# A change to a kernel

A Trainium2 kernel in raw Bass. Each change is traced through the code before it is run; then its result is given, and at the end why.

## The inputs

From the reference program:

~~~python
kernel_name = 'mk_seq_preln_d1_jaxref_r8_61decb'
_drawn_inputs = setup_inputs
def setup_inputs(seed: int=0):
    np.random.seed(seed)
    _w = jnp.asarray
    def _L0_attn_setup():
        import jax, jax.numpy as jnp
        import numpy as np
        import math
        NH, NKV, D = (32, 8, 128)
        def _alibi_slopes(n):
            cp2 = 2 ** math.floor(math.log2(n))
            base = 2.0 ** (-8.0 / cp2)
            slopes = base ** np.arange(1, cp2 + 1, dtype=np.float32)
            if cp2 != n:
                extra_base = 2.0 ** (-4.0 / cp2)
                extra = extra_base ** np.arange(1, 1 + 2 * (n - cp2), 2, dtype=np.float32)
                slopes = np.concatenate([slopes, extra])
            return slopes.astype(np.float32)
        key = jax.random.key(seed)
        k1, k2, k3 = jax.random.split(key, 3)
        B, S, H = (4, 128, 512)
        qkv_out = NH * D + 2 * NKV * D
        return {'hidden_states': jax.random.normal(k1, (B, S, H), jnp.float32) * 0.02, 'w_qkv': jax.random.normal(k2, (H, qkv_out), jnp.float32) * 0.02, 'w_o': jax.random.normal(k3, (NH * D, H), jnp.float32) * 0.02}
    _L0_attn_in = _L0_attn_setup()
    def _L0_ffn_setup():
        import jax, jax.numpy as jnp
        import numpy as np
        IN_F = 512
        OUT_F = 512
        N_CLUSTERS = 64
        THRESHOLD = 0.01
        TEMPERATURE = 0.1
        BATCH, SEQ = (4, 256)
        key = jax.random.key(seed)
        k1, k2, k3, k4, k5 = jax.random.split(key, 5)
        s = 1.0 / np.sqrt(IN_F)
        return {'input': jax.random.normal(k1, (BATCH, SEQ, IN_F), dtype=jnp.float32), 'weight': jax.random.normal(k2, (OUT_F, IN_F), dtype=jnp.float32) * s, 'bias': jax.random.uniform(k3, (OUT_F,), dtype=jnp.float32, minval=-s, maxval=s), 'centroids': jax.random.normal(k4, (N_CLUSTERS, IN_F), dtype=jnp.float32) * s, 'assignments': jax.random.randint(k5, (OUT_F,), 0, N_CLUSTERS, dtype=jnp.int32)}
    _L0_ffn_in = _L0_ffn_setup()
    _d = {'L0_attn_hidden_states': _L0_attn_in['hidden_states'], 'L0_attn_w_qkv': _L0_attn_in['w_qkv'], 'L0_attn_w_o': _L0_attn_in['w_o'], 'L0_ffn_weight': _L0_ffn_in['weight'], 'L0_ffn_bias': _L0_ffn_in['bias'], 'L0_ffn_centroids': _L0_ffn_in['centroids'], 'L0_ffn_assignments': _L0_ffn_in['assignments']}
    _x0 = _d['L0_attn_hidden_states']
    _d['L0_attn_hidden_states'] = jax.random.normal(jax.random.fold_in(jax.random.key(seed), 1), (8, 256, 512), dtype=_x0.dtype)
    del _x0
    return _d
def setup_inputs(seed=0):
    import zlib
    import numpy as np
    out = dict(_drawn_inputs(seed))
    spreads = {}
    factors = {'L0_ffn_bias': 3.354}
    for name, (base, spread) in spreads.items():
        noise = np.random.default_rng([zlib.crc32(name.encode()), seed]).standard_normal(out[name].shape)
        drawn = base * np.exp(spread * noise) if base else spread * noise
        out[name] = jnp.asarray(drawn.astype(out[name].dtype))
    for name, factor in factors.items():
        out[name] = (out[name] * factor).astype(out[name].dtype)
    return out
~~~

## The kernel

This version passes the check below. Parts that the changes do not touch are left out, as marked.

~~~python
from contextlib import ExitStack
import concourse.bass as bass
from concourse import mybir
ALU = mybir.AluOpType
ACT = mybir.ActivationFunctionType
F32 = mybir.dt.float32
F32R = mybir.dt.float32r
BF16 = mybir.dt.bfloat16
I32 = mybir.dt.int32
AX_X = mybir.AxisListType.X
AX_XY = mybir.AxisListType.XY
P = 128
BATCH, SEQ, HID = 8, 256, 512
NH, NKV, D = 32, 8, 128
HPG = NH // NKV
TOK = BATCH * SEQ
TILES = TOK // P
NC = HID // P
UT = 512
QUADS = TOK // UT
TPQ = UT // P
UNITS = NKV * QUADS
QKV_W = (HPG + 2) * D
# ... lines 24 to 27 left out
CLUSTERS = 64
# ... lines 29 to 31 left out
PROJ_OUTS = 6
CHUNKS = 6
PAIRS = 4
# ... lines 35 to 37 left out
BLK = 32
QTILES = 4
def build(nc, x_in, w_qkv, w_o, w_ffn, b_ffn, cents, assign, out):
    ctx = ExitStack()
    with ctx:
        def sem(name):
            return ctx.enter_context(nc.semaphore(name))
        def sb(name, shape, dt, where=ctx):
            return where.enter_context(nc.sbuf_tensor(name, shape, dt))
# ... lines 47 to 65 left out
        raw = sb("raw", [P, 2, QKV_W], F32, att)
        wqkv_hi = sb("wqkv_hi", [P, NC, QKV_W], F32R, att)
        wqkv_lo = sb("wqkv_lo", [P, NC, QKV_W], F32R, att)
        wo_hi = sb("wo_hi", [P, HPG, HID], F32R, att)
        wo_lo = sb("wo_lo", [P, HPG, HID], F32R, att)
# ... lines 71 to 75 left out
        v_lo = sb("v_lo", [P, TPQ, D], F32R, att)
        prob = sb("prob", [P, PROB_TILES, 512], F32, att)
        pT_hi = sb("pT_hi", [P, 2, 512], F32R, att)
        whole = ExitStack()
        ring_whole = sb("ring_whole", [P, RING, 512], F32, whole)
        whole.close()
        ring = sb("ring", [P, RING, 512], F32R, att)
        early = ExitStack()
        early_x = sb("early_x", [P, TPQ, HID], F32, early)
        early.close()
        oT_hi = sb("oT_hi", [P, 3, 512], F32R, att)
        oT_lo = sb("oT_lo", [P, 3, 512], F32R, att)
        bias = sb("bias", [P, HPG, SEQ], F32, att)
        dist = sb("dist", [P, SEQ], F32, att)
# ... lines 90 to 94 left out
        wT_hi, wT_lo = xnT[:, 1, 0], xnT[:, 1, 1]
# ... lines 96 to 100 left out
        w_raw = sb("w_raw", [P, NC, HID], F32, ffn)
        c_raw = sb("c_raw", [P, 2 * NC, CLUSTERS], F32, ffn)
# ... lines 103 to 105 left out
        cT = sb("cT", [P, NC, 2, CLUSTERS], F32R, ffn)
# ... lines 107 to 114 left out
        ps = ctx.enter_context(nc.psum_tensor("ps", [P, 8, 512], F32))
        PJ = (0, 1)
        TR = (2, 3)
# ... lines 118 to 121 left out
        first_loaded = [sem(f"first_loaded{c}") for c in range(NC)]
        first_o_loaded = [sem("first_o_loaded0"), sem("first_o_loaded1")]
        raw_loaded = [sem("raw_loaded0"), sem("raw_loaded1")]
        last_loaded = [sem("last_loaded0"), sem("last_loaded1")]
        assign_loaded = sem("assign_loaded")
        wc_loaded = sem("wc_loaded")
        bias_loaded = sem("bias_loaded")
        stored = sem("stored")
        pool_step = sem("pool_step")
        pool_marks = sem("pool_marks")
        ident_ready = sem("ident_ready")
        dist_sq = sem("dist_sq")
        raw_split = sem("raw_split")
# ... lines 135 to 140 left out
        qkv_mm = sem("qkv_mm")
# ... lines 142 to 154 left out
        pT_hi_done = sem("pT_hi_done")
# ... lines 156 to 162 stand in the diff
        dve_step = sem("dve_step")
# ... lines 164 to 171 left out
        ln_lo_done = sem("ln_lo_done")
# ... lines 173 to 180 left out
        oT_lo_done = sem("oT_lo_done")
# ... lines 182 to 190 left out
        v_out = sem("v_out")
# ... lines 192 to 198 stand in the diff
        last_step = sem("last_step")
# ... lines 200 to 203 left out
        def first_raw(c):
            at = (QUADS - 1) * TPQ * HID + (c - 2) * QKV_W
            return raw[:, c, :] if c < 2 else acc[:, at:at + QKV_W]
# ... lines 207 to 243 left out
        def is_first(u):
            return isinstance(u, int) and u == 0
        def is_second(u):
            return isinstance(u, int) and u == 1
# ... lines 248 to 254 stand in the diff
        STORES = ((0, 4), (4, 4), (8, 4), (12, 2), (14, 1))
        def rows(q, j=0, n=TPQ):
            return bass.ds(q * (TPQ * HID) + j * HID, n * HID)
# ... lines 258 to 269 left out
        def head_slices(e):
            b, part = e // 3, e % 3
# ... lines 272 to 276 left out
        def chunk_of(c):
            b, part = c // 3, c % 3
# ... lines 279 to 300 left out
        def by_tail(u, c):
            return isinstance(u, int) and u == UNITS and c >= 3
        def ln_tile(L, j):
            if stats_by_act(L):
                return early_x[:, j, :]
            if j < PROB_TILES:
                return prob[:, j, :]
            if isinstance(L, int) and L == 0:
                return vT[:]
            if isinstance(L, int) and L >= 6:
                return bias[:, 2 * (L - 6):2 * (L - 6) + 2, :].rearrange("p h k -> p (h k)")
            return prob[:, 0, :]
# ... lines 313 to 323 stand in the diff
            for t in range(TPQ):
                sp.dma_start(acc[:, t * HID:(t + 1) * HID], x_in[t * P:(t + 1) * P, :]).then_inc(tile_loaded[t], 16)
# ... lines 326 to 332 left out
            for h in range(2):
                sp.wait_ge(raw_split, h + 1)
                load_o(0, h)
            sp.wait_ge(raw_split, NC)
            load_x(3)
            def turn_out(v, c):
                sp.wait_ge(p_turned, v * CHUNKS + c + 1)
                sp.dma_start(turned[c], whole_slot(c)).then_inc(p_out[c], 16)
            def turn_in(v, c):
                sp.wait_ge(p_out[c], v * 16 + 16)
                sp.dma_start(whole_slot(c).rearrange("p (i x) -> p i x", i=P // BLK),
                             turned[c].rearrange("(i r) (j x) -> (r j) i x", i=P // BLK, j=P // BLK)).then_inc(p_in[c], 16)
            def scores_out(v, b):
                sp.wait_ge(keys_turned, v * 2 + b + 1)
                sp.dma_start(turned_s[b], score_tile(b)).then_inc(s_out[b], 16)
            def scores_in(v, b):
                sp.wait_ge(s_out[b], v * 16 + 16)
# ... lines 350 to 364 left out
            def turn_second(v):
# ... lines 366 to 369 left out
                turn_out(v, 5)
# ... lines 371 to 380 stand in the diff
                turn_second(v)
# ... lines 382 to 390 left out
            def turn_v(v):
                sp.wait_ge(v_turned, v + 1)
                sp.dma_start(turned_v, vT[:]).then_inc(v_out, 16)
                sp.wait_ge(v_out, v * 16 + 16)
# ... lines 395 to 408 left out
            for h in range(2, HPG):
                sp.wait_ge(raw_split, NC + h - 1)
# ... lines 411 to 435 left out
            sp.dma_start(assigned[:].bitcast(I32),
                         assign.rearrange("(a n) -> a n", a=1).broadcast_to([CLUSTERS, HID])).then_inc(assign_loaded, 16)
            sp.wait_ge(raw_split, 2 * NC * NKV)
            sp.dma_start(bias_bc[:], b_ffn.rearrange("(a n) -> a n", a=1).broadcast_to([P, HID])).then_inc(bias_loaded, 16)
# ... lines 440 to 442 left out
            last = UNITS - 1
# ... lines 444 to 454 left out
            for t, n in STORES:
                sp.wait_ge(final, t + n)
                sp.dma_start(out[t * P:(t + n) * P, :].rearrange("(t p) d -> p t d", p=P),
                             acc[:, t * HID:(t + n) * HID].rearrange("p (t d) -> p t d", t=n)).then_inc(stored, 16)
            for half in range(2):
                cols = slice(half * (HID // 2), (half + 1) * (HID // 2))
                sp.wait_ge(final, TILES + half)
                sp.dma_start(out[(TILES - 1) * P:, cols], acc[:, (TILES - 1) * HID + cols.start:(TILES - 1) * HID + cols.stop]).then_inc(stored, 16)
            sp.wait_ge(stored, 16 * (len(STORES) + 2))
        @block.gpsimd
        def _(pool):
            pool.sem_inc(pT_lo_done, CHUNKS)
            pool.memset(ident[:], 0.0).then_inc(pool_step, 1)
# ... lines 468 to 470 left out
            pool.iota(dist[:], [[-1, SEQ]], base=P, channel_multiplier=1,
                      allow_small_or_imprecise_dtypes=True).then_inc(pool_step, 1)
            pool.wait_ge(pool_step, 2)
            pool.affine_select(out=ident[:], in_=ident[:], compare_op=ALU.not_equal, fill=1.0, base=0,
                               pattern=[[-1, P]], channel_multiplier=1).then_inc(ident_ready, 1)
# ... lines 476 to 492 stand in the diff
                pool.wait_ge(raw_split, g * (2 * NC) + n + 1)
                if n + 2 < 2 * NC:
                    load_o(g, n + 2 - NC)
                else:
                    load_qkv(g + 1, n + 2 - 2 * NC)
            def split_qkv(g):
                for c in range(NC):
                    if c == 2:
# ... lines 501 to 516 stand in the diff
                                   ALU.subtract).then_inc(pT_lo_done, 1)
            def sum_scores(u, b):
                pool.wait_ge(s_in[b], u * 16 + 16)
                pool.wait_ge(bias_ready, group_count(u))
                by_head = score_tile(b).rearrange("p (i h c) -> p h i c", i=P // BLK, h=HPG)
# ... lines 522 to 528 left out
            def v_lo_part(u):
                pool.wait_ge(v_hi_done, u + 1)
                pool.tensor_tensor(v_lo[:].rearrange("p t (a e) -> p a t e", a=P // BLK),
                                   vT[:].rearrange("p (a t e) -> p a t e", a=P // BLK, t=TPQ),
                                   v_hi[:].rearrange("p t (a e) -> p a t e", a=P // BLK).bitcast(F32),
                                   ALU.subtract).then_inc(v_lo_done, 1)
# ... lines 535 to 540 left out
            def group(g, last):
# ... lines 542 to 544 left out
                pool.sem_inc(pool_marks, 1)
                pool.tensor_scalar(bias[:], bias[:], ALIBI_BASE ** HPG, 1.0, ALU.mult, ALU.mult).then_inc(bias_ready, 1)
                load_after(g, 2)
                load_after(g, 3)
                for c in range(3, CHUNKS):
                    pT_lo_part(u, c)
                v_lo_part(u)
                sum_scores(u, 0)
                pool.wait_ge(wo_mm, g * (4 * QUADS) + 4)
                split_o(g, 0)
# ... lines 555 to 565 stand in the diff
                pT_lo_part(u + 1, 5)
                if not last:
                    load_after(g, 2 * NC - 2)
# ... lines 569 to 574 stand in the diff
                    for c in range(3, CHUNKS):
                        pT_lo_part(u + 3, c)
                    pool.wait_ge(qkv_mm, (g + 1) * (PROJ_OUTS * QUADS))
                    split_qkv(g + 1)
            SETUP = 2 - NC
# ... lines 580 to 583 left out
            pool.wait_ge(raw_split, NC - 1)
            pool.wait_ge(w_last_lo, 1)
            pool.sem_inc(raw_split, 1)
# ... lines 587 to 596 left out
            pool.wait_ge(dist_sq, 3 + HPG)
            pool.sem_inc(bias_ready, 1)
# ... lines 599 to 604 left out
            pool.wait_ge(raw_split, 2 * NC)
            pool.sem_inc(wo_ready, 1)
# ... lines 607 to 617 left out
            pool.wait_ge(qkv_mm, PROJ_OUTS * QUADS)
# ... lines 619 to 622 left out
            def with_bias(p, j):
                at = rows(p, j, 1)
                if p < 2:
                    pool.wait_ge(hits_done, p + 1)
                    pool.tensor_scalar(selected[:, at], bias_bc[:], selects(p)[:, j:j + 1], 1.0, ALU.mult,
                                       ALU.mult).then_inc(bias_scaled, 1)
# ... lines 629 to 633 left out
            plain_body(UNITS - 1)
            with_bias(1, 0)
            with_bias(1, 1)
# ... lines 637 to 644 stand in the diff
                    with_bias(p, j)
        @block.scalar
        def _(act):
            act.sem_inc(pT_hi_done, CHUNKS)
            act.sem_inc(oT_hi_done, QTILES)
            act.sem_inc(cl_exp_done, 1)
# ... lines 651 to 658 left out
            def ln_squares(L):
                act.wait_ge(sums_done, 1)
                act.activation(negmean[:], sums[:], ACT.Copy, scale=-1.0 / HID).then_inc(means_done, 1)
                act.wait_ge(means_done, 1)
                for j in range(TPQ):
                    ins = act.activation(ring_whole[:, j, :], acc[:, rows(L, j, 1)], ACT.Square, bias=negmean[:, j:j + 1],
                                         accum_out=squares[:, j:j + 1])
# ... lines 666 to 671 stand in the diff
                act.wait_ge(qkv_mm, u * PROJ_OUTS + i + 1)
                src = ps[:, proj_bank(u, i), :]
                if i == 0:
                    ins = act.activation(kT[:, :, 0, :], src.rearrange("p (t k) -> p t k", t=TPQ), ACT.Copy)
# ... lines 676 to 678 left out
            def pT_hi_part(u, c):
                act.wait_ge(pv_mm, u * CHUNKS + c - 1)
                if by_tail(u, c):
                    act.wait_ge(tail_pT_mm, c - 2)
                    source = ps[:, TR[c % 2], :]
                else:
                    act.wait_ge(p_in[c], u * 16)
                    source = whole_slot(c)
                act.activation(pT_hi[:, c % 2, :], source, ACT.Copy).then_inc(pT_hi_done, 1)
            def oT_hi_part(u, k):
                act.wait_ge(pv_mm, u * CHUNKS + LAST_CHUNK[k] + 1)
                act.activation(oT_view(u, oT_hi, k), pv_view(u, k), ACT.Copy).then_inc(oT_hi_done, 1)
# ... lines 691 to 696 left out
            def normalise(u, pair):
                act.wait_ge(rinv_done, u * PAIRS + pair + 1)
                b = pair // 2
                last = isinstance(u, int) and u == UNITS - 1 and pair == PAIRS - 1
# ... lines 701 to 707 left out
            def v_hi_part(u):
                act.wait_ge(v_in, u * 16 + (16 + 16 * (P // BLK) if isinstance(u, int) and u == UNITS - 1 else 16))
# ... lines 710 to 791 left out
            def second_unit(u):
# ... lines 793 to 810 left out
                oT_hi_part(u, 3)
# ... lines 812 to 814 left out
                normalise(u, 0)
# ... lines 816 to 822 stand in the diff
            ln_root(0)
# ... lines 824 to 832 left out
            second_unit(1)
# ... lines 834 to 845 stand in the diff
            exps(u - 1, 3)
            exps(u - 1, 4)
# ... lines 848 to 858 stand in the diff
            oT_hi_part(u, 2)
            ln_root(6)
            oT_hi_part(u, 3)
# ... lines 862 to 873 left out
        def _(dve):
# ... lines 875 to 879 left out
            dve.sem_inc(oT_lo_done, QTILES)
            dve.sem_inc(added, QTILES)
# ... lines 882 to 885 left out
            def ln_var(L):
                if stats_by_act(L):
                    dve.wait_ge(squares_done, 1)
                    dve.tensor_scalar(rs[:, 0, :], squares[:], 1.0 / HID, LN_EPS, ALU.mult, ALU.add).then_inc(var_ready, 1)
                    return
                dve.wait_ge(ln_step, ln_base(L) + 1)
                dve.sem_inc(dve_marks, 1)
# ... lines 893 to 909 left out
            def ln_apply(L, j, quad, u=None):
# ... lines 911 to 920 left out
                if stats_by_act(L):
                    dve.tensor_scalar(ln_tile(L, j), acc[:, rows(quad, j, 1)], negmean[:, j:j + 1], rs[:, 5, j:j + 1],
                                      ALU.add, ALU.mult).then_inc(ln_ready, 1)
                else:
                    dve.tensor_scalar(ln_tile(L, j), acc[:, rows(quad, j, 1)], meanvar[:, j, 0:1], rs[:, 5, j:j + 1],
# ... lines 926 to 931 stand in the diff
                dve.wait_ge(qkv_hi_done, u * (PROJ_OUTS - 1) + i + 1)
                src = ps[:, proj_bank(u, i), :]
                if i == 0:
                    ins = dve.tensor_tensor(kT[:, :, 1, :], src.rearrange("p (t k) -> p t k", t=TPQ),
                                            kT[:, :, 0, :].bitcast(F32), ALU.subtract)
# ... lines 937 to 940 left out
            def turn_v(u):
                dve.wait_ge(qkv_mm, u * PROJ_OUTS + PROJ_OUTS)
                dve.wait_ge(v_lo_done, u)
                dve.wait_ge(p_turned, u * CHUNKS)
                dve.transpose(vT[:].rearrange("p (b t e) -> p t b e", b=P // BLK, t=TPQ),
                              ps[:, proj_bank(u, PROJ_OUTS - 1), :].rearrange("p (t b c) -> p t b c", t=TPQ, b=P // BLK)).then_inc(v_turned, 1)
            def turn_scores(u, b):
# ... lines 948 to 953 left out
                dve.transpose(score_tile(b).rearrange("p (j h c) -> p h j c", h=HPG, c=BLK),
                              ps[:, score_bank(u, 3 * b), :].rearrange("p (h r j) -> p h j r", h=HPG, j=P // BLK)).then_inc(keys_turned, 1)
            def turn(v, c):
# ... lines 957 to 964 left out
                if qt == 0:
                    source = score_tile(b).rearrange("p (j h c) -> p h j c", j=P // BLK, h=HPG)
                else:
                    source = prob[:, 1:3, :].rearrange("p t (e k) -> p (t e) k", e=2)[:, :, kt * P:(kt + 1) * P]
                    source = source.rearrange("p h (j c) -> p h j c", c=BLK)
                dve.transpose(whole_slot(c).rearrange("p (j h c) -> p h j c", h=HPG, c=BLK), source).then_inc(p_turned, 1)
            def tail_pT_lo_part(c):
                dve.wait_ge(pT_hi_done, UNITS * CHUNKS + c + 1)
                dve.wait_ge(pv_mm, UNITS * CHUNKS + (1 if c == CHUNKS - 1 else c - CHUNKS + 1))
                dve.tensor_tensor(ring_slot(c), ps[:, TR[c % 2], :], pT_hi[:, c % 2, :].bitcast(F32),
                                  ALU.subtract).then_inc(tail_pT_lo, 1)
            def oT_lo_part(u, k):
                dve.wait_ge(oT_hi_done, u * QTILES + k + 1)
                dve.tensor_tensor(oT_view(u, oT_lo, k), pv_view(u, k), oT_view(u, oT_hi, k).bitcast(F32),
                                  ALU.subtract).then_inc(oT_lo_done, 1)
# ... lines 980 to 983 left out
            def add_bias(u, e):
                b, part = e // 3, e % 3
# ... lines 986 to 991 left out
                dve.wait_ge(s_mm, u * BIASED + 3 * b + part + 2)
                dve.sem_inc(dve_marks, 1)
# ... lines 994 to 1009 left out
            def cluster_bias(p):
# ... lines 1011 to 1014 left out
                dve.tensor_scalar(cl_bias[:], cl_nmax[:], INV_TEMP, None, ALU.mult).then_inc(cl_max_done, 1)
            def cluster_hits(p):
# ... lines 1017 to 1019 left out
                for j in range(TPQ):
# ... lines 1021 to 1026 stand in the diff
                                  cl_exp[:].rearrange("p (t c) -> p c t", c=CLUSTERS), AX_X, ALU.max).then_inc(ffn_step, 1)
                ffn_wait(p, 4)
                dve.sem_inc(hits_done, 1)
            def last_max():
# ... lines 1031 to 1037 left out
                dve.tensor_scalar(cl_bias[:], cl_nmax[:], INV_TEMP, None, ALU.mult).then_inc(cl_max_done, 1)
            def last_cluster_hits():
                dve.wait_ge(cl_exp_done, QUADS + 1)
                dve.tensor_scalar(cl_rinv[:], cl_sum[:], THRESHOLD, None, ALU.mult).then_inc(last_step, 1)
# ... lines 1042 to 1049 left out
                dve.sem_inc(hits_done, 1)
            def dense_part(p, quad, j):
# ... lines 1052 to 1054 left out
                dve.scalar_tensor_tensor(selected[:, at], ps[:, dense_bank(p, j), :], selects(p)[:, j:j + 1], selected[:, at],
                                         ALU.mult, ALU.add).then_inc(dense_out, 1)
            def body(u, proj, attn, L=None, quad=None, source=None, p=None, lag=2):
                for i in range(PROJ_OUTS + lag - 2):
# ... lines 1059 to 1078 left out
                    if attn:
# ... lines 1080 to 1085 left out
                        if i - lag in (1, 2):
                            oT_lo_part(u, i - lag - 1)
                    if L is not None and attn:
                        if i == 1:
                            ln_scale(L)
                            ln_apply(L, 0, source, u)
# ... lines 1092 to 1101 stand in the diff
                            ln_stats_of(L, source, 1)
                        elif i == 1:
                            ln_stats_of(L, source, 2)
                            ln_stats_of(L, source, 3)
# ... lines 1106 to 1117 left out
                if is_first(u):
# ... lines 1119 to 1136 left out
                    ln_lo(2, 0, 2)
                    ln_lo(2, 1, 2)
                    turn(u, 2)
# ... lines 1140 to 1149 stand in the diff
                    add_bias(u, 0)
                    add_bias(u, 1)
                    invert_sums(u, 0)
                add_out(u, 1)
                if p is not None:
                    cluster_bias(p)
                    if p == 1:
# ... lines 1157 to 1162 stand in the diff
                    add_bias(u, 1)
                if p == 0:
                    dense_part(p, source, 1)
                if p is not None:
# ... lines 1167 to 1217 left out
            dve.sem_inc(dense_out, TPQ)
# ... lines 1219 to 1228 left out
            dve.tensor_tensor(wqkv_lo[:, NC - 1, :], first_raw(NC - 1), wqkv_hi[:, NC - 1, :].bitcast(F32),
                              ALU.subtract).then_inc(w_last_lo, 1)
# ... lines 1231 to 1234 left out
            dve.tensor_scalar(dist[:], bias[:, 3, :], -0.5, None, ALU.mult).then_inc(dist_ready, 1)
# ... lines 1236 to 1238 left out
            second_unit(1)
# ... lines 1240 to 1250 stand in the diff
            dve.tensor_scalar(onehot[:], assigned[:], cluster_id[:], None, ALU.is_equal).then_inc(onehot_ready, 1)
            dve.wait_ge(bias_loaded, 16)
            body(UNITS - 2, True, True, 4, 0, 0, 0)
            body(UNITS - 1, True, True, 5, 0, 1, 1)
            u = UNITS
# ... lines 1256 to 1264 left out
            dve.wait_ge(added, u * QTILES)
# ... lines 1266 to 1275 stand in the diff
            tail_pT_lo_part(4)
            ln_var(6)
            tail_pT_lo_part(5)
            oT_lo_part(u, 2)
# ... lines 1280 to 1298 left out
            for j in range(TPQ):
# ... lines 1300 to 1305 stand in the diff
            dve.wait_ge(sel_mm, 2)
# ... lines 1307 to 1320 left out
            for half in range(2):
# ... lines 1322 to 1325 left out
                dve.scalar_tensor_tensor(selected[:, at], ps[:, (PV[1], TR[0])[half], cols], selects(3)[:, 3:4], selected[:, at],
                                         ALU.mult, ALU.add).then_inc(dense_out, 1)
# ... lines 1328 to 1330 left out
        def _(pe):
# ... lines 1332 to 1339 left out
            pe.sem_inc(pv_mm, CHUNKS)
            pe.sem_inc(wo_mm, QTILES)
# ... lines 1342 to 1346 left out
            def ln_transpose(L, j):
                pe.wait_ge(ln_ready, L * TPQ + j + 1)
                if stats_by_act(L):
                    if j == 0:
                        pe.wait_ge(scores_biased, 2)
                    elif j >= 2:
                        pe.wait_ge(ln_lo_done, L * TPQ + j - 1)
                elif not own_banks(L) and j == TPQ - 1:
                    pe.wait_ge(ln_lo_done, L * TPQ + 1)
                for c in range(NC):
                    ins = pe.transpose(ps[:, ln_bank(L, j), c * P:(c + 1) * P], ln_tile(L, j)[:, c * P:(c + 1) * P], ident[:])
                ins.then_inc(ln_mm, 1)
            def project_first():
# ... lines 1360 to 1373 left out
                for i in range(2):
                    for c in range(NC):
                        if i == 0:
# ... lines 1377 to 1393 stand in the diff
                for h in range(HPG):
                    col = (h % 2) * SEQ + kt * P
                    source = prob[:, 1 + h // 2, col:col + P] if qt else prob[:, 0, h * P:(h + 1) * P]
                    ins = pe.transpose(ps[:, TR[c % 2], h * P:(h + 1) * P], source, ident[:])
# ... lines 1398 to 1469 left out
            def dense(p, j, chunks=range(NC)):
                at = slice(j * P, (j + 1) * P)
                n = p * TPQ + j
                if 0 in chunks and n < FFN_TAIL:
                    pe.wait_ge(dense_out, n + 3)
                elif 0 in chunks and p == QUADS - 1 and j < 2:
                    pe.wait_ge(dense_out, n + 1)
                x_hi, x_lo = ffn_x(p)
                for c in chunks:
                    term = ((x_hi[:, c, at], x_lo[:, c, at]), (wT_hi[:, c, :], wT_lo[:, c, :]))
                    ins = three_pass(ps[:, dense_bank(p, j), :], [term], c == 0, c == NC - 1)
                if NC - 1 in chunks:
                    ins.then_inc(dense_mm, 1)
            def body(u, proj, attn, L=None, p=None, lag=2):
                for i in range(PROJ_OUTS + lag - 2):
                    if proj and i < PROJ_OUTS:
# ... lines 1486 to 1488 left out
                        elif i > 2:
                            pe.wait_ge(qk_lo_done, 4 if is_first(u) and i == PROJ_OUTS - 1 else u * 5 + i - 2)
                        if not is_first(u) or i > 1:
                            project(u, i)
                        elif i == 0:
                            project_first()
                    if attn:
# ... lines 1496 to 1508 stand in the diff
                if attn:
# ... lines 1510 to 1560 left out
            def second_unit(u):
                project(u, 0)
                ln_transpose(2, 0)
                ln_transpose(2, 1)
                project(u, 1)
                pe.wait_ge(keys_turned, 1)
                project(u, 2)
# ... lines 1568 to 1574 stand in the diff
                pe.wait_ge(keys_turned, 2)
# ... lines 1576 to 1584 stand in the diff
                pe.wait_ge(qk_lo_done, u * 5 + 5)
# ... lines 1586 to 1665 left out
            pe.wait_ge(last_ready, 1)
# ... lines 1667 to 1676 stand in the diff
            dense(3, 1)
            dense(3, 2)
# ... lines 1679 to 1682 left out
def kernel(**inputs):
# ... lines 1684 to 1688 left out
    for name in _INS:
# ... lines 1690 to 1695 stand in the diff
        args.append(nc.dram_tensor(f"in_{name}", a.shape, mybir.dt.from_np(a.dtype), kind="ExternalInput").ap())
    args.append(nc.dram_tensor("out", [TOK, HID], F32, kind="ExternalOutput").ap())
# ... lines 1698 to 1700 left out
~~~

## The check

Each version is built for the chip and then run in the instruction-level simulator with its race detector on. The run must end, and the outputs must be finite and agree with the reference within bounds. A version can fail by a data race, a semaphore race, a deadlock, NaN or inf, wrong values, a read of memory that it has not written, or a refusal by the build. The simulator fills memory that was never written with NaN and refuses most reads of bytes that still belong to an earlier tile.

## Change 1, to the kernel above

~~~diff
--- before.py
+++ after.py
@@ -156,7 +156,6 @@
         oT_hi_done = sem("oT_hi_done")
         exp_done = sem("exp_done")
         v_hi_done = sem("v_hi_done")
-        wT_hi_done = sem("wT_hi_done")
         logitT_copied = sem("logitT_copied")
         cl_exp_done = sem("cl_exp_done")
         low_copied = sem("low_copied")
@@ -192,7 +191,7 @@
         v_in = sem("v_in")
         v_lo_done = sem("v_lo_done")
         added = sem("added")
-        wT_lo_done = sem("wT_lo_done")
+        wT_done = sem("wT_done")
         cl_max_done = sem("cl_max_done")
         hits_done = sem("hits_done")
         dense_out = sem("dense_out")
@@ -248,7 +247,7 @@
         def ln_tiles_at(u, i):
             if u < 2:
                 return {4: (0, 1), 5: (2, 3)}.get(i, ())
-            return {3: (0,), 4: (1, 2), 5: (3,)}.get(i, ())
+            return {4: (0, 1, 2), 5: (3,)}.get(i, ())
         def score_bank(u, i):
             return FIRST_SC[i] if is_first(u) else SC[i % 2]
         MASK_BANK = PJ[1]
@@ -313,11 +312,7 @@
         @block.sync
         def _(sp):
             def load_qkv(g, c):
-                rows = w_qkv[c * P:(c + 1) * P, :]
-                slot, done = first_raw(c), first_loaded[c]
-                sp.dma_start(slot[:, 0:HPG * D], rows[:, bass.ds(g * (HPG * D), HPG * D)]).then_inc(done, 16)
-                sp.dma_start(slot[:, HPG * D:HPG * D + D], rows[:, bass.ds(g * D + NH * D, D)]).then_inc(done, 16)
-                sp.dma_start(slot[:, HPG * D + D:QKV_W], rows[:, bass.ds(g * D + (NH + NKV) * D, D)]).then_inc(done, 16)
+                sp.dma_start(first_raw(c), w_qkv[bass.ds(g * HID + c * P, P), :]).then_inc(first_loaded[c], 16)
             def load_o(g, h):
                 rows = w_o[bass.ds(g * (HPG * D) + h * D, D), :]
                 sp.dma_start(raw[:, h % 2, 0:HID], rows).then_inc(first_o_loaded[h % 2], 16)
@@ -371,10 +366,7 @@
                 turn_in(v, 5)
             def last_qkv(g, c):
                 sp.wait_ge(raw_split, g * (2 * NC) + c - 1)
-                rows = w_qkv[c * P:(c + 1) * P, :]
-                kv = rows[:, NH * D:].rearrange("p (a n) -> p a n", a=2)[:, :, bass.ds(g * D, D)]
-                sp.dma_start(raw[:, c % 2, 0:HPG * D], rows[:, bass.ds(g * (HPG * D), HPG * D)]).then_inc(last_loaded[c % 2], 16)
-                sp.dma_start(raw[:, c % 2, HPG * D:QKV_W].rearrange("p (a n) -> p a n", a=2), kv).then_inc(last_loaded[c % 2], 16)
+                sp.dma_start(raw[:, c % 2, :], w_qkv[bass.ds(g * HID + c * P, P), :]).then_inc(last_loaded[c % 2], 16)
             def unit(v):
                 turn_v(v)
                 turn_first(v)
@@ -476,17 +468,31 @@
             pool.tensor_scalar(dist[:], dist[:], 1.0, None, ALU.max).then_inc(dist_sq, 1)
             pool.wait_ge(ident_ready, 1)
             pool.tensor_tensor(fold[:], ident[:, 0:CLUSTERS], ident[:, CLUSTERS:P], ALU.add).then_inc(ffn_consts, 1)
+            def split_hi(source, hi):
+                pool.sem_inc(pool_marks, 1)
+                pool.tensor_scalar(hi, source, 1.0, 1.0, ALU.mult, ALU.mult).then_inc(pool_step, 1)
+            def split_lo(source, hi, lo, count):
+                if count is not None:
+                    pool.wait_ge(pool_step, count)
+                else:
+                    pool.sem_inc(pool_marks, 1)
+                pool.tensor_tensor(lo, source, hi.bitcast(F32), ALU.subtract).then_inc(raw_split, 1)
             def split(source, hi, lo, count):
-                pool.sem_inc(pool_marks, 1)
                 if count is not None:
-                    pool.tensor_scalar(hi, source, 1.0, 1.0, ALU.mult, ALU.mult).then_inc(pool_step, 1)
-                    pool.wait_ge(pool_step, count)
-                pool.tensor_tensor(lo, source, hi.bitcast(F32), ALU.subtract).then_inc(raw_split, 1)
+                    split_hi(source, hi)
+                split_lo(source, hi, lo, count)
+            def split_dense(c):
+                pool.wait_ge(wc_loaded, 32)
+                pool.wait_ge(qkv_mm, PROJ_OUTS * (UNITS - 2))
+                if c < NC:
+                    source, hi, lo = w_raw[:, c, :], wT_hi[:, c, :], wT_lo[:, c, :]
+                else:
+                    source, hi, lo = c_raw[:, 0:NC, :], cT[:, :, 0, :], cT[:, :, 1, :]
+                split_hi(source, hi)
+                pool.wait_ge(pool_step, 2 * NC * NKV + SETUP + c + 1)
+                pool.tensor_tensor(lo, source, hi.bitcast(F32), ALU.subtract).then_inc(wT_done, 1)
             def load_qkv(g, c):
-                rows = w_qkv[c * P:(c + 1) * P, :]
-                kv = rows[:, NH * D:].rearrange("p (a n) -> p a n", a=2)[:, :, bass.ds(g * D, D)]
-                pool.dma_start(raw[:, c % 2, 0:HPG * D], rows[:, bass.ds(g * (HPG * D), HPG * D)]).then_inc(raw_loaded[c % 2], 16)
-                pool.dma_start(raw[:, c % 2, HPG * D:QKV_W].rearrange("p (a n) -> p a n", a=2), kv).then_inc(raw_loaded[c % 2], 16)
+                pool.dma_start(raw[:, c % 2, :], w_qkv[bass.ds(g * HID + c * P, P), :]).then_inc(raw_loaded[c % 2], 16)
             def load_o(g, h):
                 pool.dma_start(raw[:, h % 2, 0:HID], w_o[bass.ds(g * (HPG * D) + h * D, D), :]).then_inc(raw_loaded[h % 2], 16)
             def load_after(g, n):
@@ -501,16 +507,21 @@
                         v_lo_part(g * QUADS - 1)
                         sum_scores(g * QUADS - 1, 0)
                     if c < 2:
-                        pool.wait_ge(raw_loaded[c % 2], g * 64 - 32)
+                        pool.wait_ge(raw_loaded[c % 2], g * 48 - 32)
                     else:
-                        pool.wait_ge(last_loaded[c % 2], g * 32)
+                        pool.wait_ge(last_loaded[c % 2], g * 16)
                     split(raw[:, c % 2, :], wqkv_hi[:, c, :], wqkv_lo[:, c, :], g * (2 * NC) + SETUP + c + 1)
-            def split_o(g, h):
-                if isinstance(g, int) and g == 0:
+            def split_o(g, h, part=None):
+                if part == 1:
+                    pass
+                elif isinstance(g, int) and g == 0:
                     pool.wait_ge(first_o_loaded[h % 2], 16 * (h // 2 + 1))
                 else:
-                    pool.wait_ge(raw_loaded[h % 2], g * 64 - 32 + 16 * (h // 2 + 1))
-                split(raw[:, h % 2, 0:HID], wo_hi[:, h, :], wo_lo[:, h, :], g * (2 * NC) + SETUP + NC + h + 1)
+                    pool.wait_ge(raw_loaded[h % 2], g * 48 - 32 + 16 * (h // 2 + 1))
+                if part != 1:
+                    split_hi(raw[:, h % 2, 0:HID], wo_hi[:, h, :])
+                if part != 0:
+                    split_lo(raw[:, h % 2, 0:HID], wo_hi[:, h, :], wo_lo[:, h, :], g * (2 * NC) + SETUP + NC + h + 1)
             def pT_lo_part(u, c):
                 pool.wait_ge(pT_hi_done, u * CHUNKS + c + 1)
                 pool.tensor_tensor(ring_slot(c), whole_slot(c), pT_hi[:, c % 2, :].bitcast(F32),
@@ -555,11 +566,14 @@
                 load_after(g, NC)
                 pT_lo_part(u + 1, 0)
                 sum_scores(u, 1)
-                for h in range(1, HPG):
-                    pT_lo_part(u + 1, h)
-                    split_o(g, h)
-                    if h == 1:
-                        load_after(g, NC + 1)
+                pT_lo_part(u + 1, 1)
+                split_o(g, 1)
+                load_after(g, NC + 1)
+                pT_lo_part(u + 1, 2)
+                split_o(g, 2)
+                split_o(g, 3, 0)
+                pT_lo_part(u + 1, 3)
+                split_o(g, 3, 1)
                 pool.wait_ge(raw_split, g * (2 * NC) + 2 * NC)
                 pool.sem_inc(wo_ready, 1)
                 pT_lo_part(u + 1, 4)
@@ -569,6 +583,9 @@
                     load_after(g, 2 * NC - 1)
                 v_lo_part(u + 1)
                 sum_scores(u + 1, 0)
+                if last:
+                    for c in range(NC + 1):
+                        split_dense(c)
                 plain_body(u + 2)
                 if not last:
                     pT_lo_first(u + 3)
@@ -637,8 +654,8 @@
             pT_lo_part(UNITS, 0)
             pT_lo_part(UNITS, 1)
             sum_scores(UNITS - 1, 1)
+            pT_lo_part(UNITS, 2)
             with_bias(1, 2)
-            pT_lo_part(UNITS, 2)
             with_bias(1, 3)
             for p in range(2, QUADS):
                 for j in range(TPQ):
@@ -666,6 +683,8 @@
                 ins.then_inc(squares_done, 1)
             def ln_hi(L, j, quad):
                 act.wait_ge(ln_mm, L * TPQ + j + 1)
+                if isinstance(L, int) and L == QUADS and j == 0:
+                    act.wait_ge(wT_done, NC + 1)
                 act.activation(ln_part(quad, 0, j), ps[:, ln_bank(L, j), :].rearrange("p (c t) -> p c t", c=NC),
                                ACT.Copy).then_inc(ln_hi_done, 1)
             def proj_hi(u, i):
@@ -816,7 +835,7 @@
                 exps(u, 2)
                 normalise(u, 1)
             def first_w_hi(c):
-                act.wait_ge(first_loaded[c], 48)
+                act.wait_ge(first_loaded[c], 16)
                 act.activation(wqkv_hi[:, c, :], first_raw(c), ACT.Copy).then_inc(w_hi_done, 1)
             act.wait_ge(dist_sq, 1)
             act.activation(bias[:, 0, :], dist[:], ACT.Sqrt).then_inc(dist_sqrt, 1)
@@ -834,12 +853,6 @@
             body(2, True, True, 3, 3)
             with act.Fori(QUADS - 1, UNITS - 2) as u:
                 body(u, True, True)
-            act.wait_ge(wc_loaded, 32)
-            act.wait_ge(qkv_mm, PROJ_OUTS * (UNITS - 2))
-            for c in range(NC):
-                act.activation(wT_hi[:, c, :], w_raw[:, c, :], ACT.Copy).then_inc(wT_hi_done, 1)
-            act.wait_ge(raw_split, 2 * NC * NKV)
-            act.activation(cT[:, :, 0, :], c_raw[:, 0:NC, :], ACT.Copy).then_inc(wT_hi_done, 1)
             body(UNITS - 2, True, True, 4, 0, 0)
             body(UNITS - 1, True, True, 5, 0, 1)
             u = UNITS
@@ -848,11 +861,11 @@
             pT_hi_part(u, 0)
             pT_hi_part(u, 1)
             normalise(u - 1, 2)
+            pT_hi_part(u, 2)
             exps(u - 1, 5)
-            pT_hi_part(u, 2)
+            pT_hi_part(u, 3)
+            oT_hi_part(u, 0)
             normalise(u - 1, 3)
-            oT_hi_part(u, 0)
-            pT_hi_part(u, 3)
             oT_hi_part(u, 1)
             pT_hi_part(u, 4)
             pT_hi_part(u, 5)
@@ -926,6 +939,8 @@
                                       ALU.subtract, ALU.mult).then_inc(ln_ready, 1)
             def ln_lo(L, j, quad):
                 dve.wait_ge(ln_hi_done, L * TPQ + j + 1)
+                if isinstance(L, int) and L == QUADS and j == 0:
+                    dve.wait_ge(wT_done, NC + 1)
                 dve.tensor_tensor(ln_part(quad, 1, j), ps[:, ln_bank(L, j), :].rearrange("p (c t) -> p c t", c=NC),
                                   ln_part(quad, 0, j).bitcast(F32), ALU.subtract).then_inc(ln_lo_done, 1)
             def proj_lo(u, i):
@@ -1021,6 +1036,7 @@
                     e = cl_exp[:, j * CLUSTERS:(j + 1) * CLUSTERS]
                     ins = dve.tensor_scalar(e, e, cl_rinv[:, j:j + 1], THRESHOLD, ALU.mult, ALU.is_gt)
                 ins.then_inc(ffn_step, 1)
+            def cluster_any(p):
                 ffn_wait(p, 3)
                 dve.tensor_reduce(selects(p), cl_exp[:].rearrange("p (t c) -> p t c", t=TPQ), AX_X, ALU.max)
                 dve.tensor_reduce(quad_hits[:, bass.ds(p * CLUSTERS, CLUSTERS)],
@@ -1092,10 +1108,12 @@
                         elif i == 2:
                             ln_apply(L, 1, source, u)
                             ln_apply(L, 2, source, u)
-                        elif i == 3:
+                        elif i == 4:
                             ln_apply(L, 3, source, u)
-                        for j in ln_tiles_at(u, i - 1):
-                            ln_lo(L, j, quad)
+                            ln_lo(L, 0, quad)
+                        elif i == 5:
+                            ln_lo(L, 1, quad)
+                            ln_lo(L, 2, quad)
                     elif L is not None:
                         if i == 0:
                             ln_stats_of(L, source, 0)
@@ -1140,10 +1158,10 @@
                     ln_apply(2, 3, 2)
                     proj_lo(u + 1, 2)
                     return
+                if L is not None:
+                    ln_lo(L, 3, quad)
                 add_out(u, 0)
                 turn_scores(u, 0)
-                if L is not None:
-                    ln_lo(L, 3, quad)
                 oT_lo_part(u, 2)
                 oT_lo_part(u, 3)
                 if p is None:
@@ -1157,6 +1175,7 @@
                         add_bias(u, 0)
                         add_bias(u, 1)
                     cluster_hits(p)
+                    cluster_any(p)
                 if p == 0:
                     dense_part(p, source, 0)
                     add_bias(u, 0)
@@ -1240,11 +1259,6 @@
             body(2, True, True, 3, 3, 3)
             with dve.Fori(QUADS - 1, UNITS - 2) as u:
                 body(u, True, True)
-            for c in range(NC):
-                dve.wait_ge(wT_hi_done, c + 1)
-                dve.tensor_tensor(wT_lo[:, c, :], w_raw[:, c, :], wT_hi[:, c, :].bitcast(F32), ALU.subtract).then_inc(wT_lo_done, 1)
-            dve.wait_ge(wT_hi_done, NC + 1)
-            dve.tensor_tensor(cT[:, :, 1, :], c_raw[:, 0:NC, :], cT[:, :, 0, :].bitcast(F32), ALU.subtract).then_inc(wT_lo_done, 1)
             dve.wait_ge(ffn_consts, 3)
             dve.wait_ge(assign_loaded, 16)
             step(dve.tensor_copy(assigned[:], assigned[:].bitcast(I32)))
@@ -1266,10 +1280,10 @@
             ln_stats_of(6, 2, 0)
             invert_sums(u - 1, 3)
             ln_stats_of(6, 2, 1)
+            tail_pT_lo_part(3)
+            oT_lo_part(u, 0)
             dense_part(1, 1, 2)
             ln_stats_of(6, 2, 2)
-            oT_lo_part(u, 0)
-            tail_pT_lo_part(3)
             ln_stats_of(6, 2, 3)
             oT_lo_part(u, 1)
             dense_part(1, 1, 3)
@@ -1300,6 +1314,7 @@
                 ln_lo(7, j, LAST)
             cluster_hits(2)
             last_max()
+            cluster_any(2)
             last_cluster_hits()
             dve.wait_ge(sel_mm, 1)
             dve.tensor_scalar(cluster_sel[:], ps[0:CLUSTERS, PV[0], 0:P], 0.0, None, ALU.is_gt).then_inc(csel_ready, 1)
@@ -1377,17 +1392,18 @@
                             pe.wait_ge(*((raw_split, c + 1) if c < NC - 1 else (w_last_lo, 1)))
                         ins = one(i, c, wqkv_lo, x_hi, stop=c == NC - 1)
                     ins.then_inc(qkv_mm, 1)
-            def project(u, i):
+            def project(u, i, chunks=range(NC)):
                 col = HPG * D if i == 0 else (HPG + 1) * D if i == PROJ_OUTS - 1 else (i - 1) * D
                 flat = xnT[:].rearrange("p q s c t -> p (q s c t)")
                 at = [quad_of(u) * (2 * NC * UT) + n * UT for n in range(2 * NC)]
                 terms = [((wqkv_hi[:, c, col:col + D], wqkv_lo[:, c, col:col + D]),
                           (flat[:, bass.ds(at[c], UT)], flat[:, bass.ds(at[NC + c], UT)])) for c in range(NC)]
-                for c in range(NC):
+                for c in chunks:
                     if i == 0:
                         pe.wait_ge(raw_split, (u >> 2) * (2 * NC) + c + 1)
                     ins = three_pass(ps[:, proj_bank(u, i), :], terms[c:c + 1], c == 0, c == NC - 1)
-                ins.then_inc(qkv_mm, 1)
+                if NC - 1 in chunks:
+                    ins.then_inc(qkv_mm, 1)
             def transpose_probs(u, c):
                 b, qt, kt = chunk_of(c)
                 pe.wait_ge(probs_ready, u * PAIRS - PAIRS + pair_of(c) + 1)
@@ -1496,13 +1512,13 @@
                         if i == 1:
                             pe.wait_ge(v_lo_done, u)
                         if i == 1 and p is not None:
-                            pe.wait_ge(wT_lo_done, NC + 1)
+                            pe.wait_ge(wT_done, NC + 1)
                             pe.wait_ge(cl_exp_done, p + 1)
                             pe.wait_ge(dense_out, p * TPQ + TPQ)
                         if lag <= i < CHUNKS - 2 + lag:
                             apply_v(u, i - lag)
                     if L is not None:
-                        if attn and i == 3:
+                        if attn and i == 4:
                             pe.wait_ge(scores_biased, u * BIASED - 1)
                         for j in ln_tiles_at(u, i):
                             ln_transpose(L, j)
@@ -1568,7 +1584,6 @@
                 pe.wait_ge(qk_lo_done, u * 5 + 1)
                 project(u, 3)
                 ln_transpose(2, 2)
-                ln_transpose(2, 3)
                 pe.wait_ge(qk_lo_done, u * 5 + 2)
                 project(u, 4)
                 pe.wait_ge(v_lo_done, u)
@@ -1576,9 +1591,11 @@
                 pe.wait_ge(scores_biased, 4)
                 apply_v(u, 0)
                 pe.wait_ge(qk_lo_done, u * 5 + 3)
-                project(u, 5)
+                project(u, 5, (0, 1, 2))
                 apply_v(u, 1)
+                project(u, 5, (3,))
                 apply_v(u, 2)
+                ln_transpose(2, 3)
                 pe.wait_ge(qk_lo_done, u * 5 + 4)
                 pe.wait_ge(wo_ready, 1)
                 project_out(u, 0)
@@ -1667,10 +1684,11 @@
             for j in range(TPQ):
                 ins = pe.matmul(any_hits, last_hits[:, j * CLUSTERS:(j + 1) * CLUSTERS], ones[:], start=False, stop=j == TPQ - 1)
             ins.then_inc(sel_mm, 1)
+            dense(2, 2, (2,))
             pe.wait_ge(csel_ready, 1)
             pe.wait_ge(onehot_ready, 1)
             pe.matmul(ps[:, MASK_BANK, :], cluster_sel[:], onehot[:], start=True, stop=True).then_inc(sel_mm, 1)
-            dense(2, 2, (2, 3))
+            dense(2, 2, (3,))
             pe.wait_ge(cl_exp_done, QUADS)
             dense(2, 3)
             dense(3, 0)
@@ -1690,6 +1708,12 @@
         a = np.ascontiguousarray(inputs[name])
         if name == 'L0_attn_hidden_states':
             a = a.reshape(TOK, HID)
+        elif name == 'L0_attn_w_qkv':
+            kv = NH * D
+            a = np.ascontiguousarray(np.stack([np.concatenate([a[:, g * HPG * D:(g + 1) * HPG * D],
+                                                               a[:, kv + g * D:kv + (g + 1) * D],
+                                                               a[:, kv + (NKV + g) * D:kv + (NKV + g + 1) * D]], axis=1)
+                                               for g in range(NKV)]).reshape(NKV * HID, QKV_W))
         elif name in ('L0_ffn_weight', 'L0_ffn_centroids'):
             a = np.ascontiguousarray(a.T)
         arrays[f"in_{name}"] = a
~~~

### Trace

1. Hunks in order.
- Semaphores: `wT_hi_done` and `wT_lo_done` become one, `wT_done`.
- `ln_tiles_at`: for u>=2, tile 0 moves from i=3 to i=4.
- Weight loads: one DMA per chunk from a regrouped `w_qkv`; counts on `first_loaded`, `last_loaded`, `raw_loaded` change.
- Pool: `split` is cut in two; `split_dense` is new and writes `wT_hi/lo` (xnT quad 1) and `cT`; `split_o(g,3)` straddles a `pT_lo_part`; there is a tail swap.
- Act: waits in `ln_hi` and `first_w_hi`, dense splits removed, tail order.
- DVE: wait in `ln_lo`, `cluster_any` cut out, `ln_apply(3)` and `ln_lo` moved, dense splits removed, tail order.
- PE: `project` by chunks, `wT_done` wait, `scores_biased` wait moved to i=4, `ln_transpose(2, 3)` later, dense(2,2) split in two.
- Host: `w_qkv` becomes [8*512, 768].

2. Host layout. Group g stacks q columns g*512..+512, k columns 4096+g*128, and v columns 4096+(8+g)*128: 768 columns, 512 rows. The DMA takes rows g*512+c*128, 128 of them, into `raw[:, c % 2, :]` of width 768. The old three-piece load gave the same columns in the same order. At g=7, c=3 the rows are 3968..4095, the last ones. In bounds.

3. Load counts. `first_loaded[c]` receives 16 and `first_w_hi` waits 16. `last_loaded` gets 16 per slot per group, and the wait is g*16. `raw_loaded` per slot: the qkv load for g=1 gives 16 (wait 48-32=16); o loads give 32 and 48 (waits 48-32+16=32, then 48); the qkv load for g=2 gives 64 (wait 96-32=64). All agree, and each wait names the full total, so no partial DMA count can meet it.

4. `pool_step`. Memset and iota give 2. Group 0 adds only the four `split_o`: its first wait is 0-2+4+0+1=3, correct. Groups 1 to 7 add 8 each, total 2+4+56=62. `split_dense(0)` waits 64-2+0+1=63 and c=4 waits 67, each met only by its own hi part. `split_o(g, 3, 0)` increments, and part 1 later waits for that value; the `pT_lo_part` between them uses another semaphore. The Pool read-after-write wait that the Trainium skill's GPSIMD page asks for across cores is kept here, though the partitions are the same anyway.

5. `split_o(g,3,0)` source. It waits for `raw_loaded[1]` 48g. `load_after(g, NC + 1)` issued that load after raw_split 8g+6, that is after `split_o(g,1)`. For g=0, SP loads h=3 after raw_split NC+2=6. No cycle.

6. Are the dense operands free? `wT_hi` is xnT quad 1. The last unit with quad 1 is 29, and qkv_mm>=180 covers units 0..29. `w_raw` and `c_raw` are covered by wc_loaded 32. The removed Act wait raw_split 64 guarded `cT`; Pool has passed `pool.wait_ge(raw_split, g * (2 * NC) + 2 * NC)` = 64 in group 7 before `split_dense`. Operands are all SBUF, hence legal for Pool; shapes are [P,512] and [P,4,64].

7. What did the removed blocks order besides this? Act's qkv_mm 180 wait preceded `ln_hi(4,0)`, which overwrites xnT quad 0. The new `act.wait_ge(wT_done, NC + 1)` and its DVE twin bring it back through Pool. DVE's `onehot` write had raw_split 64 behind it through `wT_hi_done`. Its immediate printed wait is assign_loaded, which SP issues before its own raw_split wait. Could it now land too early? Body 29 on DVE does `add_out(u, 0)` on the output projection of unit 28, which uses the last group's `wo`; Pool raises `wo_ready` after raw_split 64. The PE wait for that group is left out, but that dependency is what `wo_ready` carries, so the order remains.

8. Can `wT_done` deadlock body 30? PE waits for it at i==1, just after `pe.wait_ge(v_lo_done, u)`. Pool reaches `split_dense` after `v_lo_part(29)`, already needed there, and `sum_scores(29,0)`. That one needs `turn_scores(29,0)` from the end of DVE body 29 and the SP round trip, before any unit 29 probability is turned. Neither needs PE past i=1 of body 30. wc_loaded was formerly awaited before body 30. Closed.

9. LN schedule, u=2, 30, 31, lag 2, so i=0..5. DVE applies tile 0 at i=1 and tiles 1, 2 at i=2. PE transposes 0, 1, 2 at i=4, after `scores_biased`. The old order already left 0, 1, 2 without bank waits between them. DVE at i=4 does `ln_apply(3)`, which reuses `prob[:, 0, :]` when the prob tiles are exhausted; PE frees it at i=4. It then does `ln_lo(0)`, and PE's i=5 transpose of tile 3 waits for ln_lo_done L*4+1. `ln_apply(3)` precedes `ln_lo(0)`, so ln_ready arrives. `ln_lo` 0 at i=4 and 1, 2 at i=5 equal the old `ln_tiles_at(u, i - 1)` placement. `ln_lo(3)` now precedes `turn_scores`; Act's position for `ln_hi(3)` is left out.

10. `second_unit`. `ln_transpose(2, 3)` follows `apply_v(u, 2)` and waits for ln_lo_done 8+3-1=10. If Act did `ln_hi(2,3)` before `pT_hi_part(1,2)`, a cycle would exist; those Act lines are left out. Project 5 in chunks (0,1,2), then (3): start at c=0, stop at c=3, and only chunk 3 raises `qkv_mm`. `apply_v` between them targets a PV bank, so the `first_mm` rule of the Trainium skill's PSUM page leaves the open group alone.

11. `cluster_any(2)` after `last_max`. It reads `cl_exp`, while `last_max` has already raised `cl_max_done`, which lets Act's last exp start. If that exp writes `cl_exp`, there is a race. Its output and any further wait are left out; the last quad has its own `last_hits`, `last_step` and functions, so a separate target is possible. It stays open. For p=0 and 1 the two halves are adjacent, as before.

12. Tail, u=32. Act's `pT_hi_part(u,3)` needs tail_pT_mm 1, whose probabilities would come from pair 2; `normalise(u-1,2)` is earlier. It also needs pv_mm 194, from `apply_v` 0 and 1. `pT_hi_part(u,2)` needs 193 and its turned chunk. `exps(u-1,5)` feeds `invert_sums(3)`, then `normalise(3)`, and chunks 4 and 5 come later. DVE's `tail_pT_lo_part(3)` waits for that Act step, and Pool's `pT_lo_part(UNITS,2)` follows Act's earlier chunk 2. No printed cycle. Dense(2,2) chunk 2 before `csel_ready` keeps its order and its single `dense_mm`.

13. Weighing. No printed line gives a certain fault. The riskiest new accesses are the dense splits, closed by qkv_mm 180, Pool's own raw_split 64 and `wT_done` NC+1. The open risks are the `cl_exp` read after `last_max` (a race) and, below it, the hidden Act order around `ln_hi(2,3)`. The forecast is that the version passes, with the race as the main alternative.

Verdict before the run: it passes the check (chance of passing: 69 in 100).

### Result

The version failed with a data race.

~~~text
RaceCondition: Single-core race (core 0)
READ(early_x) without proper synchronization with prior op WRITE(oT_lo) which is DVE instruction #98, but this READ is only synchronized with DVE instructions through #93.
Prior Instruction I-2221 : DVE TensorTensor wait:S[oT_hi_done]>=5 out=[dt.float32r@oT_lo_set:[[1536, 128], [1, 512]]] in=[dt.float32@ps_set+2048:[[4096, 128], [32, 4], [128, 4], [1, 32]], dt.float32@oT_hi_set:[[1536, 128], [1, 512]]] op=AluOpType.subtract  update:S[oT_lo_done]++1
Current Instruction I-3455 :  PE Matmult wait:S[ln_lo_done]>=10 out=[dt.float32@ps_set+1024:[[4096, 128], [1, 128]]] in=[dt.float32@ident_set:[[128, 128], [1, 128]], dt.float32@early_x_set+1536:[[2048, 128], [1, 128]]] start_tensor_calc=True stop_tensor_calc=True is_transpose=True tile_size=(128, 128) tile_position=(0, 0) 
~~~

## Trying a fix

The message says PE reads `early_x` from element 1536 (tile 3) with no order against DVE's earlier write of `oT_lo`, elements 0 to 511. `early.close()` frees `early_x` before `oT_hi` and `oT_lo` are placed: `oT_hi` takes its 1536 first elements, so tile 3 shares bytes with the start of `oT_lo`. The write waits for `oT_hi_done` 5, unit 1's `oT_hi_part(u, 0)`. That waits only on `pv_mm`, likely raised to its count by one of the `apply_v` calls of unit 1. The reader, waiting for `ln_lo_done` 10, is `ln_transpose(2, 3)`, which the change moved behind all three `apply_v` calls. The repair has to read tile 3 before `apply_v(u, 0)`; the former place behind `ln_transpose(2, 2)` does so with its other orderings known. The remaining tiles are already read earlier.

~~~diff
--- before.py
+++ after.py
@@ -1585,4 +1585,5 @@
                 project(u, 3)
                 ln_transpose(2, 2)
+                ln_transpose(2, 3)
                 pe.wait_ge(qk_lo_done, u * 5 + 2)
                 project(u, 4)
@@ -1596,5 +1597,4 @@
                 project(u, 5, (3,))
                 apply_v(u, 2)
-                ln_transpose(2, 3)
                 pe.wait_ge(qk_lo_done, u * 5 + 4)
                 pe.wait_ge(wo_ready, 1)
~~~

Tile 3 is read before any `pv_mm` increment of this unit, so the chain from `apply_v` through `oT_hi_done` to the `oT_lo` write orders the overwrite behind the read. The wait for `ln_lo_done` 10 and the order of `ln_mm` are those of the passing version; the split of project 5 stays. The main risk is a later fault that this early race hid: `cluster_any(2)` reading `cl_exp` after `last_max`, or the reordered tail. Chance of passing: 77 in 100.

The patched version passed the check.

The run confirms that reading tile 3 before the `apply_v` calls closes the race, though not on a chip, where the patched version was not run. It cures the fault and gives up only the later place of `ln_transpose(2, 3)`. "The repair has to read tile 3 before `apply_v(u, 0)`" is too strong: DVE could wait for the transpose instead. Which `apply_v` call meets Act's wait rests on the left-out `LAST_CHUNK`.

## Why change 1 failed

Tensors opened after a closed `ExitStack` reuse its bytes, so a read through the old name needs an order before the next write under the new one. The code's allocation lines give this rule. `ln_mm` counts the transpose, but the overwrite was not held back by the count for tile 3. Before the change, the `pv_mm` chain ordered the overwrite behind the read only because the transpose stood ahead of `apply_v` in PE's program order. A chip is exposed too (not run): the Trainium skill's overview page calls unsynchronised access to the same memory a real hazard, and tile 3 could be transposed from attention residue.

The trace in hindsight. Step 10 examined the moved `ln_transpose(2, 3)` and went wrong. It computed the wait of 10 and asked about a cycle with Act and about the open accumulation group, but never asked which bytes the transpose reads or who next writes them. It never named `early_x`.

The printed `early.close()`, directly followed by the `oT_hi` and `oT_lo` lines, shows the alias, and `return early_x[:, j, :]` gives the tile.

Step 1 listed the move as only "later", with no buffer named, and step 13 kept it only as a risk in the hidden Act order. Its judgement that the dense splits were the riskiest new accesses was wrong: the access that failed was the moved read of tile 3.

Step 11's open question, `cluster_any(2)` after `last_max`, stands unchanged in the patched version, where the check reported nothing. The race that step 13 kept as its alternative was a different pair. Step 10's possible cycle around `ln_hi(2,3)` falls away there, because the transpose is back ahead of the `apply_v` calls.

To carry over. When a read is moved later past instructions that release another engine, compute the byte range of its buffer, including tensors allocated right after a closed `ExitStack`, and find the next writer of those bytes and the wait that held it back.
